# A change to a kernel

A Trainium2 kernel in raw Bass. Each change is traced through the code before it is run; then its result is given, and at the end why.

## The inputs

From the reference program:

~~~python
kernel_name = 'mk_gnn_resnorm_d4_gnn_r8_561e7b'
~~~

The reference program's inputs, by name, type and shape:

~~~text
x: float32 [12500, 16]
src: int32 [412500]
dst: int32 [412500]
edge_attr_16: float32 [412500, 16]
edge_type_8: int32 [412500]
L0_gnn_edge_emb: float32 [8, 256]
L0_gnn_w_ih: float32 [48, 16]
L0_gnn_w_hh: float32 [48, 16]
L0_gnn_b_ih: float32 [48]
L0_gnn_b_hh: float32 [48]
L1_gnn_We: float32 [16, 256]
L1_gnn_be: float32 [256]
L1_gnn_bias: float32 [16]
L2_gnn_W1: float32 [8, 16, 16]
L2_gnn_root1: float32 [16, 16]
L2_gnn_b1: float32 [16]
L2_gnn_W2: float32 [8, 16, 16]
L2_gnn_root2: float32 [16, 16]
L2_gnn_b2: float32 [16]
L3_gnn_W1: float32 [64, 32]
L3_gnn_b1: float32 [64]
L3_gnn_W2: float32 [16, 64]
L3_gnn_b2: float32 [16]
~~~

## The kernel

This version passes the check below. Parts that the changes do not touch are left out, as marked.

~~~python
from contextlib import ExitStack, contextmanager
import concourse.bass as bass
import concourse.mybir as mybir
import numpy as np
F32, I32, BF16 = mybir.dt.float32, mybir.dt.int32, mybir.dt.bfloat16
F16, F8, I16 = mybir.dt.float16, mybir.dt.float8e4, mybir.dt.int16
ALU = mybir.AluOpType
ACT = mybir.ActivationFunctionType
AX = mybir.AxisListType
P = 128
N_NODES = 12500
N_EDGES = 412500
# ... lines 13 to 24 left out
Q = 4
QUADS = -(-BLOCKS // Q)
C = 5
SPARE = 3
FIFTH = 3277
RING = 8
# ... lines 31 to 34 left out
NT = GROUPS + 1
# ... lines 36 to 64 left out
    sb = lambda name, shape, dt=F32: ctx.enter_context(nc.sbuf_tensor(name, shape, dt))
# ... lines 66 to 74 left out
    m.upper_b = sb("upper_b", [P, P], BF16)
    m.ones_b = sb("ones_b", [P, P], BF16)
# ... lines 77 to 87 left out
    m.last = sb("last", [1, BLOCKS], I32)
# ... lines 89 to 108 left out
    sb = lambda name, shape, dt=F32: ctx.enter_context(nc.sbuf_tensor(name, shape, dt))
# ... lines 110 to 127 left out
def load_and_constants(nc, m, e, a, tables, rec, spills):
    with ExitStack() as ctx:
        sb = lambda name, shape, dt=F32: ctx.enter_context(nc.sbuf_tensor(name, shape, dt))
# ... lines 131 to 147 left out
        span = sb("span", [BLOCKS, 8])
        span_i = sb("span_i", [BLOCKS, 4], I32)
        odd = sb("odd", [1, 2], I32)
        need = sb("need", [1, QUADS, Q])
# ... lines 152 to 163 left out
        rows_ready, cols_in_psum, cols_taken, w0_in_psum, ends_ready, ends_in_psum, span_ready, span_in_psum = (
            sem(n) for n in ("rows_ready", "cols_in_psum", "cols_taken", "w0_in_psum", "ends_ready", "ends_in_psum",
# ... lines 166 to 168 left out
        with nc.Block() as block:
            @block.sync
            def _(sp):
# ... lines 172 to 183 left out
                whole = (BLOCKS - 1) * P
                sp.dma_start(m.x[:, 0:BLOCKS - 1, 0:D],
                             a["x"][0:whole, :].rearrange("(b p) f -> p b f", p=P)).then_inc(x_in, 16)
                sp.dma_start(m.x[0:LAST_NODES, BLOCKS - 1, 0:D], a["x"][whole:N_NODES, :]).then_inc(x_in, 16)
# ... lines 188 to 191 left out
                for r in rec:
                    sp.dma_start(r[0:SLOTS, :].rearrange("(b p j) f -> p b (j f)", p=P, j=NT),
                                 wide_zero[:, :].unsqueeze(1).to_broadcast([P, QUADS, NT * RW])).then_inc(zeroed, 16)
                    n += 1
                for spill in spills:
                    w = spill.shape[1]
                    sp.dma_start(spill.rearrange("(b p) f -> p b f", p=P),
                                 wide_zero[:, 0:w].unsqueeze(1).to_broadcast([P, BLOCKS + 1, w])).then_inc(zeroed, 16)
# ... lines 200 to 202 left out
            def small_loads():
# ... lines 204 to 232 left out
                for p in range(3):
                    for side in range(2):
                        at = (3 * side + p) * (D + 1)
                        for n in range(2):
                            part = (n + side) % 2
# ... lines 238 to 280 left out
            def _(pe):
                pe.wait_ge(consts_made, 4)
                with pe.Fori(0, LOAD_GROUPS) as j:
                    pe.wait_ge(rows_ready, j + 1)
# ... lines 285 to 301 left out
            def _(dve):
                v = nc.vector
                count = [0]
                def link(ins):
                    count[0] += 1
                    ins.then_inc(dve_step, 1)
                    dve.wait_ge(dve_step, count[0])
# ... lines 309 to 322 left out
                with dve.Fori(0, LOAD_GROUPS) as j:
# ... lines 324 to 326 left out
                    last.then_inc(rows_ready, 1)
# ... lines 328 to 336 left out
                link(v.tensor_tensor(has2[:, :, :], per_tile(tmax), per_block(m.first), ALU.is_ge))
# ... lines 338 to 343 left out
                v.tensor_copy(m.w0a[:, 0:3 * D], ps_w[:, :])
                dve.wait_ge(ends_in_psum, 1)
                link(v.tensor_reduce(span[:, 0:2], ps_e[0:BLOCKS, :, :], AX.X, ALU.max))
                link(v.tensor_scalar(span[:, 2:3], span[:, 1:2], -1.0, T_BIG, ALU.mult, ALU.add))
                link(v.tensor_scalar(span[:, 2:3], span[:, 2:3], float(REAL_TILES - 1), None, ALU.min))
                link(v.tensor_scalar(span[:, 0:1], span[:, 0:1], float(REAL_TILES), None, ALU.min))
                link(v.tensor_tensor(span[:, 3:4], span[:, 0:1], span[:, 2:3], ALU.subtract))
# ... lines 351 to 360 stand in the diff
                v.tensor_copy(start_tile[:, :, :].rearrange("a n q -> a (n q)")[:, 0:BLOCKS], ps_s[0:1, 1, 0:BLOCKS])
                link(v.tensor_copy(need[:, :, :].rearrange("a n q -> a (n q)")[:, 0:BLOCKS], ps_s[0:1, 2, 0:BLOCKS]))
                v.memset(sofar[0][:, 0:1], 0.0)
                link(v.tensor_reduce(sofar[0][:, 1:QUADS + 1], need[:, :, :], AX.X, ALU.max))
                link(v.tensor_scalar(limit[:, :], sofar[0][:, 1:QUADS + 1], -float(C), float(TILES - C), ALU.mult, ALU.add))
                v.tensor_tensor(m.quad_tile0[:, :, :], start_tile[:, :, :],
                                limit[:, :].unsqueeze(2).to_broadcast([1, QUADS, Q]), ALU.min)
# ... lines 368 to 410 left out
                link(v.tensor_copy(m.upper_b[:, :], m.upper[:, :]))
                v.memset(m.ones_b[:, :], 1.0)
def sort_pass(nc, m, e, attr, rec, lines, stream, tail):
    with ExitStack() as ctx:
        sb = lambda n, shape, dt=F32: ctx.enter_context(nc.sbuf_tensor(f"sort_{n}", shape, dt))
        pb = lambda n, shape: ctx.enter_context(nc.psum_tensor(f"sort_{n}", shape, F32))
        sem = ctx.enter_context(stage_semaphores(nc, "sort"))
        ring = sb("ring", [P, RING, Q, C, RW])
        idx = sb("idx", [P, RING, Q, C], I32)
        keys = sb("keys", [P, RING, Q, C])
        key_bias = sb("key_bias", [P, QUADS, Q])
        hot_all = sb("hot", [P, 2, 2, Q // 2 * (C + 1) * NT], BF16)
        hots_of = hot_all.rearrange("p a w (q c g) -> p a w q c g", q=Q // 2, c=C + 1)
        row_first = sb("row_first", [P, QUADS])
        row = sb("row", [P, NT])
        base = sb("base", [P, Q, NT])
        before = sb("before", [P, Q, C, NT])
        rank, off, inside, here, slot, away, part, whole, over = (
            sb(n, [P, Q, C]) for n in ("rank", "off", "inside", "here", "slot", "away", "part", "whole", "over"))
        late_wide = sb("late", [P, Q * (C + 1)], BF16)
        late_of = late_wide.rearrange("p (q c) -> p q c", q=Q)
        late = late_of[:, :, 0:C]
        late_base = sb("late_base", [P, Q])
        none = sb("none", [P, Q, C], I32)
        trash = sb("trash", [P, Q, C])
        recb = sb("recb", [P, 2, NT, RW])
        cols = sb("cols", [P, 2, 2, 3, NT], F16)
        square = sb("square", [P, 2, NT])
        cols_t = sb("cols_t", [3 * NT, 2, P], F16)
        rows = [sb(f"rows{h}", [3, NT, 2, P], F16) for h in range(2)]
        window = sb("window", [3, SPREAD + 1, P], F16)
# ... lines 442 to 452 left out
        hi1 = [ends_room[:, hi_at + h * SORT_SHARE * BLOCKS:hi_at + (h + 1) * SORT_SHARE * BLOCKS]
               .rearrange("p (t n) -> p t n", n=BLOCKS) for h in range(2)]
        HALF = Q // 2
        ps_count = pb("ps_count", [P, 2, 2, 512])
        ps_sums = ps_count[:, :, :, 0:HALF * (C + 1) * NT].rearrange("p a w (q c g) -> p a w q c g", q=HALF, c=C + 1)
        ps_before = ps_sums[:, :, :, :, 0:C, :]
        ps_total = ps_sums[:, :, :, :, C, :]
        ps_late_all = pb("ps_late", [P, 512])
        ps_cols = ps_late_all[0:3 * NT, P:3 * P].rearrange("p (w n) -> p w n", w=2)
        ps_late_sums = ps_late_all[:, 0:Q * (C + 1)].rearrange("p (q c) -> p q c", q=Q)
        ps_late = ps_late_sums[:, :, 0:C]
        ps_late_total = ps_late_sums[:, :, C]
        ps_rows = pb("ps_rows", [P, 2, 4, P])
        ps_hist = pb("ps_hist", [P, 512])
# ... lines 467 to 479 stand in the diff
        landed = [m.dma_sem(f"sort_landed{k}") for k in range(2)]
# ... lines 481 to 487 stand in the diff
        SEL_T = SPREAD * ROW_GROUPS
        GROUPS_ALL = SEL_T + ROW_GROUPS
        MIDDLE = SPREAD * P // 2
        def quad_range(eng, n):
            i0 = eng.value_load(m.quad_steps[0:1, bass.ds(n, 1)], min_val=0, max_val=1 << 20)
            i1 = eng.value_load(m.quad_steps[0:1, bass.ds(n + 1, 1)], min_val=1, max_val=1 << 20)
            return i0, i1
# ... lines 495 to 497 left out
        def all_steps(eng):
            i0 = eng.value_load(m.quad_steps[0:1, QUADS:QUADS + 1], min_val=1, max_val=1 << 20)
            i1 = eng.value_load(m.quad_steps[0:1, QUADS + 1:QUADS + 2], min_val=RING, max_val=1 << 20)
            return i0, i1
# ... lines 502 to 505 left out
        def place_of(i):
            return bass.ds(i & (RING - 1), 1)
# ... lines 508 to 514 left out
        with nc.Block() as block:
            @block.sync
            def _(sp):
                edges = attr.rearrange("(t p) f -> p t f", p=P)
                def load_attrs(n):
                    i0, i1 = quad_range(sp, n)
                    t0 = first_tiles(sp, n)
                    with sp.Fori(i0, i1) as i:
                        sp.wait_ge(attr_in, i * (16 * Q))
                        sp.sem_inc(sp_passed, 1)
                        sp.wait_ge(scattered, i + 1)
                        sp.sem_inc(sp_passed, 1)
                        for q in range(Q):
                            sp.dma_start(ring[:, place_of(i), q, :, 0:D].squeeze(1),
                                         edges[:, tiles(t0[q] + local(i, i0) * C, C), :]).then_inc(attr_in, 16)
                def load_records(b, n, q):
                    sp.wait_ge(rec_in, b * 16)
                    sp.sem_inc(sp_passed, 1)
                    sp.wait_ge(built, b + 1)
                    sp.sem_inc(sp_passed, 1)
# ... lines 535 to 537 left out
                def lay_rows(b, h):
                    sp.wait_ge(cols_taken, b + 1)
                    sp.sem_inc(sp_passed, 1)
                    sp.wait_ge(rows_ready, b * GROUPS_ALL + GROUPS_ALL)
                    sp.sem_inc(sp_passed, 1)
                    sp.dma_start(lines[h].rearrange("r j w n -> (r j) w n"), cols_t[:, :, :]).then_inc(lines_out, 16)
                    sp.wait_ge(lines_out, b * 16 + 16)
                    sp.sem_inc(sp_passed, 1)
                    sp.dma_start(rows[h][0:3, :, :, :], lines[h]).then_inc(rows_in[h], 16)
                def store(b, h):
                    sp.wait_ge(built, b + 1 + 2)
                    sp.sem_inc(sp_passed, 1)
                    sp.wait_ge(rows_taken, b * GROUPS_ALL + GROUPS_ALL + 2)
                    sp.sem_inc(sp_passed, 1)
                    sp.wait_ge(stored, b * 32 + 64)
                    sp.sem_inc(sp_passed, 1)
                    sp.dma_start(stream[bass.ds(b, 1), :, :].squeeze(0), made[:, h, 0:ST_CODE // 2]).then_inc(stored, 16)
                    sp.dma_start(tail[bass.ds(b, 1), :, :].squeeze(0), made[:, h, ST_CODE // 2:]).then_inc(stored, 16)
                def move_blocks(n, blocks):
                    _, i1 = quad_range(sp, n)
                    sp.wait_ge(scattered, i1 + RING)
                    sp.sem_inc(sp_passed, 1)
# ... lines 560 to 574 left out
                i0, i1 = all_steps(sp)
                with sp.Fori(i0, i1) as i:
                    sp.wait_ge(attr_in, i * (16 * Q))
                    sp.sem_inc(sp_passed, 1)
                    sp.wait_ge(scattered, i + 1)
                    sp.sem_inc(sp_passed, 1)
                    for q in range(Q):
                        sp.dma_start(ring[:, place_of(i), q, :, 0:D].squeeze(1), edges[:, 0:C, :]).then_inc(attr_in, 16)
# ... lines 583 to 591 left out
            def _(pool):
                _, end = all_steps(pool)
                with pool.Fori(0, end, RING) as u:
                    for s in range(RING):
                        pool.wait_ge(fields_ready, u + s + 1)
                        pool.sem_inc(passed, 1)
                        pool.wait_ge(attr_in, u * (16 * Q) + (s + 1) * (16 * Q))
                        pool.sem_inc(passed, 1)
                        pool.wait_ge(idx_ready, u + s + 1)
                        pool.sem_inc(passed, 1)
                        for c in range(C):
                            at = s * C + c
                            pool.wait_ge(landed[at & 1], u * (16 * Q * C // 2) + (at >> 1) * (16 * Q))
                            if c == 1:
                                pool.sem_inc(scattered, 1)
                            else:
                                pool.sem_inc(passed, 1)
# ... lines 609 to 612 left out
                for k in range(2):
                    pool.wait_ge(landed[k], end * (16 * Q * C // 2))
                    pool.sem_inc(passed, 1)
                pool.sem_inc(scattered, 1)
            @block.scalar
            def _(act):
                act.sem_inc(scattered, RING - 1)
                act.wait_ge(ring_made, READY)
                def make_keys(n, i, tile, t0):
# ... lines 622 to 624 left out
                    last.then_inc(keys_ready, 1)
                def prepare(n):
                    i0, i1 = quad_range(act, n)
                    t0 = first_tiles(act, n)
                    act.wait_ge(scattered, i0 + 1)
                    if not isinstance(n, int):
                        act.wait_ge(hot_made, i0 + n)
                    make_keys(n, i0, 0, t0)
                    with act.Fori(i0, i1) as i:
                        for q in range(Q):
                            now = tiles(t0[q] + local(i, i0) * C, C)
                            last = nc.scalar.copy(ring[:, place_of(i), q, :, D + 1:D + 5].squeeze(1), e.fields[:, now, :])
                        last.then_inc(fields_ready, 1)
                        act.wait_ge(scattered, i + 2)
                        make_keys(n, i + 1, local(i + 1, i0) * C, t0)
                def pads():
                    i0, i1 = all_steps(act)
                    with act.Fori(i0, i1) as i:
                        act.wait_ge(scattered, i + 1)
                        nc.scalar.copy(ring[:, place_of(i), 0, :, D + 1:D + 5].squeeze(1), e.fields[:, 0:C, :]).then_inc(fields_ready, 1)
# ... lines 645 to 648 left out
                def take_rows(b, h):
                    act.wait_ge(stored, b * 32 + 32)
                    act.sem_inc(act_passed, 1)
                    now = hots(h)
                    by_window = now[:, 0:GROUPS * SPREAD * P].rearrange("p (j k n) -> p j k n", k=SPREAD, n=P)
                    for n in range(GROUPS_ALL):
                        w, first, count = tiles_of(n)
                        act.wait_ge(rows_ready, b * GROUPS_ALL + (n + 1 + 2 * GROUPS_ALL))
# ... lines 657 to 666 left out
                        nc.scalar.activation(out, row_bank(n)[:, 0:count, :], ACT.Relu, bias=window_bias[:, w:w + 1],
                                             saturate=False).then_inc(rows_taken, 1)
# ... lines 669 to 683 left out
            def _(pe):
                mm = nc.tensor.matmul
                def count(a):
                    now = bass.ds(a & 1, 1)
                    pe.wait_ge(hot_made, a + 1)
                    pe.wait_ge(taken, a + 1)
                    for w in range(2):
                        mm(ps_count[:, now, w, 0:HALF * (C + 1) * NT].squeeze(1), m.upper_b[:, :],
                           hot_all[:, now, w, :].squeeze(1), start=True, stop=False, skip_group_check=True)
                        for d in range(1, C + 1):
                            last = mm(ps_sums[:, now, w, :, d:C + 1, :].squeeze(1), m.ones_b[:, :],
                                      hots_of[:, now, w, :, 0:C + 1 - d, :].squeeze(1), start=False, stop=d == C,
                                      skip_group_check=True)
                    last.then_inc(counted, 1)
                def count_late(i):
                    pe.wait_ge(late_made, i + 1)
                    mm(ps_late_all[:, 0:Q * (C + 1)], m.upper_b[:, :], late_wide[:, :], start=True, stop=False, skip_group_check=True)
                    for d in range(1, C + 1):
                        last = mm(ps_late_sums[:, :, d:C + 1], m.ones_b[:, :], late_of[:, :, 0:C + 1 - d], start=False,
                                  stop=d == C, skip_group_check=True)
                    last.then_inc(late_counted, 1)
                def one_quad(n, b):
# ... lines 706 to 712 stand in the diff
                    pe.wait_ge(codes_made, b + 1)
                    pe.wait_ge(cols_taken, b)
                    for what in range(2):
                        last = mm(ps_cols[:, what, :], cols[:, h, what, :, :].rearrange("p r j -> p (r j)"), m.ident_h[:, :],
                                  start=True, stop=True, skip_group_check=True)
                    last.then_inc(cols_turned, 1)
                def spread(b, h, turns):
                    pe.wait_ge(rows_in[h], turns * 16 + 16)
                    pe.sem_inc(pe_passed, 1)
                    for n in range(GROUPS_ALL):
                        w, first, count = tiles_of(n)
                        what = int(w >= SPREAD)
                        pe.wait_ge(rows_taken, b * GROUPS_ALL + max(n - len(row_banks) + 3, 2))
# ... lines 726 to 729 left out
                        last.then_inc(rows_ready, 1)
# ... lines 731 to 740 left out
                pe.sem_inc(rows_ready, 2 * GROUPS_ALL)
# ... lines 742 to 753 left out
                        turn_cols(b + 1, (b + 1) & 1)
                    spread(b, b & 1, b >> 1)
                    count_sources(b, b & 1)
                mm(hist, m.zeros[:, 0:P], m.zeros[:, 0:BLOCKS], start=False, stop=True, skip_group_check=True)\
                    .then_inc(hist_done, 1)
            @block.vector
            def _(dve):
                v = nc.vector
                v.memset(hot_all[:, :, :, :], 0.0)
                v.memset(late_wide[:, :], 0.0)
                v.memset(ring[:, :, :, :, :], 1.0).then_inc(ring_made, 1)
                v.memset(late_base[:, :], float(SLOTS)).then_inc(ring_made, 1)
                v.memset(zero_rec[:, :], 0.0).then_inc(ring_made, 1)
                for c in range(C):
                    spare = SPARE - 1 if c == C - 1 else c & 1
                    for made_of in (trash, none):
                        v.tensor_scalar(made_of[:, :, c], m.trash_row[:, :].to_broadcast([P, Q]), float(spare * P), None,
                                        ALU.add).then_inc(ring_made, 1)
                v.tensor_scalar(row_first[:, :], m.first[:, 0:QUADS], float(NT), None, ALU.mult).then_inc(ring_made, 1)
                for q in range(Q):
                    v.tensor_scalar(key_bias[:, :, q], m.minus_first[:, 0:QUADS], 3.0 * NT, -float(q * P * NT), ALU.mult, ALU.add)\
                        .then_inc(ring_made, 1)
                laid = [0]
                def link(ins):
                    laid[0] += 1
                    ins.then_inc(line_made, 1)
                    dve.wait_ge(line_made, laid[0])
# ... lines 781 to 795 left out
                dve.sem_inc(counted, 2)
                dve.sem_inc(taken, 2)
                dve.sem_inc(rows_taken, 2)
                dve.sem_inc(built, 2)
                def find(i, n):
                    a = i + n
                    now = bass.ds(a & 1, 1)
                    dve.wait_ge(counted, a + 1)
                    dve.wait_ge(keys_ready, a + 1)
                    shape = [P, Q, C, NT]
# ... lines 806 to 812 stand in the diff
                    done = [0]
                    def made_one(ins):
                        done[0] += 1
                        ins.then_inc(step, 1)
                        return done[0]
                    def need(number):
                        dve.wait_ge(step, number)
                    dve.wait_ge(counted, a + 3)
                    halves = lambda x: x.rearrange("p (w q) c g -> p w q c g", w=2)
                    for w in range(2):
                        n_before = made_one(v.tensor_tensor(
                            halves(before[:, :, :, :])[:, w, :, :, :], ps_before[:, now, w, :, :, :].squeeze(1),
                            base[:, w * HALF:(w + 1) * HALF, :].unsqueeze(2).to_broadcast([P, HALF, C, NT]), ALU.add))
                    n_off = made_one(v.tensor_scalar(off[:, :, :], my_keys, row[:, 0:1], None, ALU.subtract))
                    need(n_before)
                    v.tensor_tensor(base[:, :, :].rearrange("p (w q) g -> p w q g", w=2),
                                    base[:, :, :].rearrange("p (w q) g -> p w q g", w=2),
                                    ps_total[:, now, :, :, :].squeeze(1), ALU.add).then_inc(taken, 1)
                    n_mine = made_one(v.tensor_tensor(before[:, :, :, :], before[:, :, :, :],
                                                      hots_of[:, now, :, :, 0:C, :].squeeze(1)
                                                      .rearrange("p w q c g -> p (w q) c g"), ALU.mult))
                    need(n_off)
                    n_inside = made_one(v.tensor_scalar(inside[:, :, :], off[:, :, :], 0.0, None, ALU.is_ge))
                    need(n_mine)
                    n_rank = made_one(v.tensor_reduce(rank[:, :, :], before[:, :, :, :], AX.X, ALU.add))
# ... lines 838 to 843 stand in the diff
                    need(n_slot)
                    need(n_here)
                    n_away = made_one(v.tensor_tensor(away[:, :, :], slot[:, :, :], trash[:, :, :], ALU.subtract))
                    need(n_away)
# ... lines 848 to 867 stand in the diff
                    dve.wait_ge(idx_ready, i0)
                    v.memset(base[:, :, :], 0.0)
                    v.tensor_scalar(row[:, :], m.iota[:, 0:NT], row_first[:, bass.ds(n, 1)], None, ALU.add)\
# ... lines 871 to 879 stand in the diff
                    dve.wait_ge(ends_summed, b + 1)
                    dve.sem_inc(dve_passed, 1)
                    for k, (out, w) in enumerate(((hi1, BLOCKS), (lo1, P))):
                        shape = [P, SORT_SHARE, w]
                        last = v.tensor_tensor(out[h], sources[:, h, k, :].unsqueeze(2).to_broadcast(shape),
                                               m.iota[:, 0:w].unsqueeze(1).to_broadcast(shape), ALU.is_equal, saturate=False)
                    last.then_inc(ends_made, 1)
                def columns(b, h):
# ... lines 888 to 890 left out
                    v.tensor_scalar(x[:, 0, :], recb[:, h, :, D + 1:D + 2].squeeze(2), -float(MIDDLE), None, ALU.add)
# ... lines 892 to 897 left out
                    v.tensor_tensor(cols[:, h, :, 1, :], square[:, :, :], cols[:, h, :, 0, :], ALU.subtract).then_inc(codes_made, 1)
                def build(b, h):
                    now = hots(h)
# ... lines 901 to 916 left out
                    dve.wait_ge(codes_made, b + 1)
                    dve.sem_inc(built, 1)
# ... lines 919 to 926 left out
                i0, i1 = all_steps(dve)
                with dve.Fori(i0, i1) as i:
                    dve.wait_ge(scattered, i + 1)
                    v.tensor_copy(idx[:, place_of(i), :, :].squeeze(1), none[:, :, :])\
                        .then_inc(idx_ready, 1)
# ... lines 932 to 956 left out
def spill_pass(nc, m, name, rec, table, sums, wide, by_attr):
    cols = wide * D + (0 if by_attr else TYPES)
    with ExitStack() as ctx:
        sb = lambda n, shape, dt=F32: ctx.enter_context(nc.sbuf_tensor(f"{name}_{n}", shape, dt))
# ... lines 961 to 969 left out
        place = sb("place", [P, 1])
# ... lines 971 to 974 left out
        src_ready, turned, same_made, outer_made, sums_ready, place_made, out_ready, step, passed = (
# ... lines 976 to 978 left out
        def count(eng):
            return [0] + [eng.value_load(m.spill[0:1, q:q + 1], min_val=1, max_val=TILES * Q) for q in range(1, Q + 1)]
        def total(eng):
            return eng.value_load(m.spill[0:1, Q:Q + 1], min_val=1, max_val=TILES * Q)
        with nc.Block() as block:
            @block.sync
            def _(sp):
                n = count(sp)
                for q in range(Q):
                    with sp.Fori(n[q], n[q + 1]) as i:
                        sp.wait_ge(out_ready, i + 1)
                        sp.sem_inc(passed, 1)
# ... lines 991 to 993 left out
            def _(pool):
                n = total(pool)
                with pool.Fori(0, n) as i:
                    pool.wait_ge(src_ready, i + 1)
                    pool.sem_inc(passed, 1)
# ... lines 999 to 1003 left out
                    pool.sem_inc(passed, 1)
# ... lines 1005 to 1028 left out
            def _(dve):
# ... lines 1030 to 1033 left out
                with dve.Fori(0, n) as i:
# ... lines 1035 to 1051 left out
                    v.tensor_tensor(place[:, :], recs[:, D + 2:D + 3], place[:, :], ALU.add).then_inc(place_made, 1)
                    dve.wait_ge(landed, i * 16 + 16)
                    kinds = recs[:, 0:AW] if by_attr else outer[:, cols - TYPES:cols]
                    v.tensor_tensor(outer[:, 0:wide * D].rearrange("p (w f) -> p w f", f=D),
                                    kinds.unsqueeze(2).to_broadcast([P, wide, D]),
                                    xg[:, :].unsqueeze(1).to_broadcast([P, wide, D]), ALU.mult).then_inc(outer_made, 1)
def kind_pass(nc, m, name, stream, spilled, layer, by_count=None, count=False, weights=(), width=D):
# ... lines 1059 to 1061 left out
    with ExitStack() as ctx:
        sb = lambda n, shape, dt=F32: ctx.enter_context(nc.sbuf_tensor(f"{name}_{n}", shape, dt))
# ... lines 1064 to 1084 left out
        (gathered, taken, expanded, added, finished, own_made, own_turned, turned_out, multiplied,
         step, passed, rows_ready, pe_passed, dve_passed, act_passed) = (
            sem(n) for n in ("gathered", "taken", "expanded", "added", "finished", "own_made", "own_turned", "turned_out",
# ... lines 1088 to 1091 left out
        with nc.Block() as block:
            @block.sync
            def _(sp):
# ... lines 1095 to 1105 left out
                def next_block(b, b2, h):
                    for q in range(BATCHES):
                        sp.wait_ge(gathered, b * BATCHES + q + 1)
                        sp.sem_inc(passed, 1)
                        load_hot(b2, q)
                        sp.wait_ge(expanded, b * BATCHES + q + 3)
                        sp.sem_inc(passed, 1)
                        load_kind(b2, q)
                        sp.wait_ge(added, b * BATCHES + q + 3)
                        sp.sem_inc(passed, 1)
# ... lines 1116 to 1137 left out
            def _(pe):
                mm = nc.tensor.matmul
                def gather(b, q, h):
                    now = hots(hot[q])
# ... lines 1142 to 1155 left out
                def scatter(b, q, h):
                    now = hots(sel[q])
# ... lines 1158 to 1167 left out
                def turn(b):
# ... lines 1169 to 1277 left out
def attr_pass(nc, m, name, stream, rec, spilled, weights):
# ... lines 1279 to 1281 left out
    with ExitStack() as ctx:
        sb = lambda n, shape, dt=F32: ctx.enter_context(nc.sbuf_tensor(f"{name}_{n}", shape, dt))
# ... lines 1284 to 1295 left out
        away = sb("away", [P, share, BLOCKS + P], BF16)
# ... lines 1297 to 1313 left out
        with nc.Block() as block:
# ... lines 1315 to 1338 left out
            def _(pool):
                g = nc.gpsimd
                with nc.Fori(0, BLOCKS, 2, engines=[pool.engine], hint_back_edge=True) as pair:
                    b = nc.s_assert_within(pair, 0, BLOCKS - 2, skip_runtime_bounds_check_because=EVEN)
                    for h in range(2):
                        now = bass.ds((b + h) * share + first_tile, share)
# ... lines 1345 to 1348 left out
            def _(pe):
                mm = nc.tensor.matmul
                def histogram(b, h):
                    pe.wait_ge(hist_made, b + 3)
                    for n in range(share):
                        last = mm(hist[:, :], ends1[h][:, n, BLOCKS:], ends1[h][:, n, 0:BLOCKS], start=False, stop=False,
                                  skip_group_check=True)
                    last.then_inc(hist_summed, 1)
                def gather(b, q, h):
                    now = hots(h)
# ... lines 1359 to 1380 left out
                def turn(b):
# ... lines 1382 to 1412 left out
                mm(hist[:, :], m.zeros[:, 0:P], m.zeros[:, 0:BLOCKS], start=False, stop=True,
                   skip_group_check=True).then_inc(multiplied, 1)
# ... lines 1415 to 1494 left out
        step = sem("step")
# ... lines 1496 to 1510 left out
def node_pass(nc, m, name, body, table_out=None):
    with ExitStack() as ctx:
        sb = lambda n, shape, dt=F32: ctx.enter_context(nc.sbuf_tensor(f"{name}_{n}", shape, dt))
# ... lines 1514 to 1516 left out
        step, to_act, from_act, x_ready = (sem(n) for n in ("step", "to_act", "from_act", "x_ready"))
        x_out = m.dma_sem(f"{name}_x_out")
        asked = []
        with nc.Block() as block:
            @block.vector
            def _(dve):
                v = nc.vector
                count = [0]
                def link(ins):
                    count[0] += 1
                    ins.then_inc(step, 1)
                    dve.wait_ge(step, count[0])
# ... lines 1529 to 1556 left out
def relu_pass(nc, m, table_out):
    h_ready, h_out = m.dma_sem("h_ready"), m.dma_sem("h_out")
    with nc.sbuf_tensor("h_keep", [P, BLOCKS, D], F32) as keep, nc.Block() as block:
# ... lines 1560 to 1573 left out
        step, to_act, from_act = (sem(n) for n in ("step", "to_act", "from_act"))
# ... lines 1575 to 1599 left out
def spill_sheaf_pass(nc, m, rec, table, sums):
    with ExitStack() as ctx:
        sb = lambda n, shape, dt=F32: ctx.enter_context(nc.sbuf_tensor(f"x4_{n}", shape, dt))
# ... lines 1603 to 1606 left out
        idx = sb("idx", [P, 2], I32)
# ... lines 1608 to 1619 left out
        part = sb("part", [P, 2, D])
# ... lines 1621 to 1623 left out
        place = sb("place", [P, 2])
# ... lines 1625 to 1631 left out
        ones_made, ids_ready, idx_ready, turned, x_ready, hid_in_psum, hid_ready, v_ready, same_made, msg_made, sums_ready, \
            place_made, out_ready, step, passed = (
# ... lines 1634 to 1636 left out
        LINKS = 17
        def total(eng):
            return eng.value_load(m.spill[0:1, Q:Q + 1], min_val=1, max_val=TILES * Q)
        with nc.Block() as block:
# ... lines 1641 to 1668 left out
            def _(pe):
                mm, tr = nc.tensor.matmul, nc.tensor.transpose
# ... lines 1671 to 1704 left out
            def _(dve):
# ... lines 1706 to 1709 left out
                with nc.Fori(0, n, engines=[dve.engine], hint_back_edge=True) as i:
                    done = [0]
                    def link(ins):
                        done[0] += 1
                        ins.then_inc(step, 1)
                        dve.wait_ge(step, i * LINKS + done[0])
# ... lines 1716 to 1754 left out
def slot_sheaf_pass(nc, m, stream, tail):
    K3 = 3 * (D + 1)
    BT = 8
    NB = NT // BT
    SUB = 4
    NS = NT // SUB
    SET = (0, 1, 2, 0, 1)
    with ExitStack() as ctx:
        sb = lambda n, shape, dt=F32: ctx.enter_context(nc.sbuf_tensor(f"sheaf_{n}", shape, dt))
# ... lines 1764 to 1792 left out
        part = sb("part", [P, BT, 2, D])
# ... lines 1794 to 1812 left out
        LINKS = 10
# ... lines 1814 to 1820 left out
        with nc.Block() as block:
# ... lines 1822 to 1935 left out
            def _(pe):
                mm = nc.tensor.matmul
                def turn(s_all, s):
                    q, first = s >> 1, (s & 1) * SUB
                    now, own_side = hots(gather[q]), side[s // (NS // 2)]
# ... lines 1941 to 1967 left out
                def reflect(s_all, s, n):
                    pe.wait_ge(hid_ready, s_all + 1)
                    if not s & 1:
                        pe.wait_ge(v_taken, n)
                        mm(ps_v, m.ones_b[0:3, :], bias8[0:3, :, :].rearrange("p k c -> p (k c)"), start=True, stop=False,
                           skip_group_check=True)
                    for c in range(SUB):
                        at = ((s & 1) * SUB + c) * 2 * D
                        last = mm(ps_v[:, at:at + 2 * D], hid[s & 1][:, c * P:(c + 1) * P], m.w3v[:, :], start=False, stop=True,
                                  skip_group_check=True)
                    last.then_inc(hid_read, 1)
                def scatter(n, q, b):
                    now = hots(sel[q])
                    pe.wait_ge(split_ready, n + 1)
                    pe.wait_ge(hot_ready, n + 1)
                    if q == 0:
                        pe.wait_ge(finished, b + 1)
                        mm(acc_bank[:, 0:6 * D], m.zeros[:, 0:P], m.zeros[:, 0:6 * D], start=True, stop=False,
                           skip_group_check=True)
                    pe.sem_inc(pe_passed, 1)
                    parts, now_t = msg3[SET[q]], hot_t[SET[q]]
                    for c in range(BT):
                        j = q * BT + c
                        mm(acc, now[:, c * P:(c + 1) * P], parts[:, :, c, 0, :], start=False, stop=False,
                           skip_group_check=True)
# ... lines 1993 to 2001 left out
                def all_sums(start):
                    for n, bank in enumerate(by_src + [acc_bank]):
                        for c in range(2):
                            last = mm(bank[:, c * 256:(c + 1) * 256], m.zeros[:, 0:P], m.zeros[:, 0:256], start=start, stop=not start,
                                      skip_group_check=True)
# ... lines 2007 to 2042 left out
            def _(dve):
                v = nc.vector
                made = [0]
                def link(ins):
                    made[0] += 1
                    ins.then_inc(parts_made, 1)
                    dve.wait_ge(parts_made, made[0])
# ... lines 2050 to 2097 left out
                def compute(n, k):
                    done = [0]
# ... lines 2100 to 2103 left out
                    def need(number):
                        dve.wait_ge(step, n * LINKS + number + 3)
# ... lines 2106 to 2159 left out
def last_nodes(nc, m, sums, out):
    with ExitStack() as ctx:
        part = [ctx.enter_context(nc.sbuf_tensor(f"part{k}", [P, BLOCKS, D], F32)) for k in range(2)]
# ... lines 2163 to 2180 left out
        with nc.Block() as block:
            @block.sync
            def _(sp):
                whole = (BLOCKS - 1) * P
# ... lines 2185 to 2283 left out
~~~

## The check

Each version is built for the chip and then run in the instruction-level simulator with its race detector on. The run must end, and the outputs must be finite and agree with the reference within bounds. A version can fail by a data race, a semaphore race, a deadlock, NaN or inf, wrong values, a read of memory that it has not written, or a refusal by the build. The simulator fills memory that was never written with NaN and refuses most reads of bytes that still belong to an earlier tile.

## Change 1, to the kernel above

~~~diff
--- before.py
+++ after.py
@@ -351,10 +351,10 @@
                 link(v.tensor_scalar(span_i[:, 0:1], span[:, 3:4], float(G - 1), 1.0, ALU.add, ALU.max))
                 link(v.tensor_scalar(span_i[:, 1:2], span_i[:, 0:1], G.bit_length() - 1, None, ALU.arith_shift_right))
                 v.tensor_scalar(span[:, 4:5], span_i[:, 1:2], 2.0, None, ALU.max)
-                link(v.tensor_scalar(span_i[:, 2:3], span[:, 3:4], float(C - 1), float(C), ALU.add, ALU.max))
+                link(v.tensor_scalar(span_i[:, 2:3], span[:, 3:4], float(C - 1), 2.0 * C, ALU.add, ALU.max))
                 link(v.tensor_scalar(span_i[:, 2:3], span_i[:, 2:3], FIFTH, None, ALU.mult))
                 link(v.tensor_scalar(span_i[:, 2:3], span_i[:, 2:3], 14, None, ALU.arith_shift_right))
-                v.memset(need[:, :, :], 1.0)
+                v.memset(need[:, :, :], 2.0)
                 v.memset(start_tile[:, :, :], 0.0)
                 v.tensor_copy(span[:, 5:6], span_i[:, 2:3]).then_inc(span_ready, 1)
                 dve.wait_ge(span_in_psum, 1)
@@ -467,13 +467,13 @@
         hist = ps_hist[:, 0:BLOCKS]
         row_banks = [ps_rows.rearrange("p w k n -> p (w k) n")]
         row_banks += [ps_count[:, a, :, :].rearrange("p w (k n) -> p (w k) n", n=P) for a in range(2)]
-        (keys_ready, fields_ready, idx_ready, scattered, hot_made, counted, taken, late_made, late_counted, step,
+        (keys_ready, fields_ready, idx_ready, scattered, hot_made, counted, taken, late_made, late_counted, step, late_step,
          rows_ready, rows_taken, codes_made, built, passed, sp_passed, base_made, ring_made, spill_made,
          dve_passed, pe_passed, act_passed, x_made, squares_made, kinds_made, cols_turned, cols_taken, line_made,
          sources_taken, ends_made, ends_summed, hist_done) = (
             sem(n) for n in (
                 "keys_ready", "fields_ready", "idx_ready", "scattered", "hot_made", "counted", "taken", "late_made",
-                "late_counted", "step", "rows_ready", "rows_taken", "codes_made", "built", "passed", "sp_passed",
+                "late_counted", "step", "late_step", "rows_ready", "rows_taken", "codes_made", "built", "passed", "sp_passed",
                 "base_made", "ring_made", "spill_made", "dve_passed", "pe_passed",
                 "act_passed", "x_made", "squares_made", "kinds_made", "cols_turned", "cols_taken", "line_made",
                 "sources_taken", "ends_made", "ends_summed", "hist_done"))
@@ -481,7 +481,8 @@
         attr_in, rec_in, lines_out, stored, wiped = (
             m.dma_sem(f"sort_{n}") for n in ("attr_in", "rec_in", "lines_out", "stored", "wiped"))
         rows_in = [m.dma_sem(f"sort_rows_in{h}") for h in range(2)]
-        LINKS = 14
+        LINKS = 11
+        LATE_LINKS = 3
         READY = 5 + 2 * C + Q
         WIDE = 8
         ROW_GROUPS = NT // WIDE
@@ -706,7 +707,9 @@
                     i0, i1 = quad_range(pe, n)
                     pe.wait_ge(rows_taken, b * GROUPS_ALL + 2)
                     count(i0 + n)
-                    with pe.Fori(i0, i1) as i:
+                    count(i0 + n + 1)
+                    count_late(i0)
+                    with pe.Fori(i0 + 1, i1) as i:
                         count(i + n + 1)
                         count_late(i)
                 def turn_cols(b, h):
@@ -806,7 +809,20 @@
                     v.tensor_tensor(hots_of[:, now, :, :, 0:C, :].squeeze(1).rearrange("p w q c g -> p (w q) c g"),
                                     keys[:, place_of(i), :, :].squeeze(1).unsqueeze(3).to_broadcast(shape),
                                     row[:, :].unsqueeze(1).unsqueeze(1).to_broadcast(shape), ALU.is_equal).then_inc(hot_made, 1)
-                def place(i, n):
+                def place_late(i):
+                    dve.wait_ge(late_counted, i + 1)
+                    v.tensor_tensor(over[:, :, :], ps_late, late_base[:, :].unsqueeze(2).to_broadcast([P, Q, C]), ALU.add)\
+                        .then_inc(late_step, 1)
+                    dve.wait_ge(late_step, 1)
+                    v.tensor_tensor(over[:, :, :], over[:, :, :], slot[:, :, :], ALU.subtract).then_inc(late_step, 1)
+                    v.tensor_tensor(late_base[:, :], late_base[:, :], ps_late_total, ALU.add)
+                    dve.wait_ge(late_step, 2)
+                    v.tensor_tensor(over[:, :, :], over[:, :, :], late[:, :, :], ALU.mult).then_inc(late_step, 1)
+                    dve.wait_ge(late_step, LATE_LINKS)
+                    dve.wait_ge(scattered, i + 1)
+                    dve.sem_inc(late_step, -LATE_LINKS)
+                    v.tensor_tensor(idx[:, place_of(i), :, :].squeeze(1), whole[:, :, :], over[:, :, :], ALU.add).then_inc(idx_ready, 1)
+                def place(i, n, before_it):
                     a = i + n
                     now = bass.ds(a & 1, 1)
                     my_keys = keys[:, place_of(i), :, :].squeeze(1)
@@ -838,6 +854,8 @@
                     need(n_inside)
                     n_here = made_one(v.scalar_tensor_tensor(here[:, :, :], off[:, :, :], float(NT), inside[:, :, :],
                                                              ALU.is_lt, ALU.mult))
+                    if before_it is not None:
+                        place_late(before_it)
                     need(n_rank)
                     v.tensor_scalar(late[:, :, :], rank[:, :, :], float(P), None, ALU.is_ge).then_inc(late_made, 1)
                     n_slot = made_one(v.scalar_tensor_tensor(slot[:, :, :], rank[:, :, :], float(NT), my_keys, ALU.mult, ALU.add))
@@ -848,20 +866,8 @@
                     n_part = made_one(v.tensor_tensor(part[:, :, :], away[:, :, :], here[:, :, :], ALU.mult))
                     need(n_part)
                     n_whole = made_one(v.tensor_tensor(whole[:, :, :], part[:, :, :], trash[:, :, :], ALU.add))
-                    dve.wait_ge(late_counted, i + 1)
-                    n_over = made_one(v.tensor_tensor(over[:, :, :], ps_late,
-                                                      late_base[:, :].unsqueeze(2).to_broadcast([P, Q, C]), ALU.add))
-                    need(n_over)
-                    n_over = made_one(v.tensor_tensor(over[:, :, :], over[:, :, :], slot[:, :, :], ALU.subtract))
-                    v.tensor_tensor(late_base[:, :], late_base[:, :], ps_late_total, ALU.add)
-                    need(n_over)
-                    n_over = made_one(v.tensor_tensor(over[:, :, :], over[:, :, :], late[:, :, :], ALU.mult))
-                    need(n_over)
                     need(n_whole)
-                    dve.wait_ge(scattered, i + 1)
                     dve.sem_inc(step, -LINKS)
-                    v.tensor_tensor(idx[:, place_of(i), :, :].squeeze(1), whole[:, :, :], over[:, :, :], ALU.add)\
-                        .then_inc(idx_ready, 1)
                     assert done[0] == LINKS, done
                 def one_quad(n):
                     i0, i1 = quad_range(dve, n)
@@ -871,9 +877,12 @@
                         .then_inc(base_made, 1)
                     dve.wait_ge(base_made, n + 1)
                     find(i0, n)
-                    with dve.Fori(i0, i1) as i:
+                    find(i0 + 1, n)
+                    place(i0, n, None)
+                    with dve.Fori(i0 + 1, i1) as i:
                         find(i + 1, n)
-                        place(i, n)
+                        place(i, n, i - 1)
+                    place_late(i1 - 1)
                     dve.sem_inc(taken, 1)
                 def split_sources(b, h):
                     dve.wait_ge(sources_taken, b + 1)
~~~

### Trace

1. The hunks, in order.
- Hunk 1: the floor in `span_i[:, 2:3]` goes from `float(C)` to `2.0 * C`; the `need` memset goes from 1.0 to 2.0.
- Hunks 2 and 3: new semaphore `late_step`; `LINKS` 14 to 11; `LATE_LINKS = 3`.
- Hunk 4 (TensorE): the first trip is peeled, `count(i0 + n + 1)` and `count_late(i0)`, and the loop starts at `i0 + 1`. It touches `ps_count`, `ps_late_all`, `counted`, `late_counted`.
- Hunks 5 to 7 (VectorE): the tail of `place` moves into `place_late(i)`, called inside the next `place`. It touches `over`, `slot`, `late`, `whole`, `late_base`, `idx`, `step`, `late_step`, `idx_ready`.
- Hunk 8: the VectorE first trip is peeled and `place_late(i1 - 1)` follows the loop.

2. Can the shortened loops be empty? The value is `max(span + 4, 10) * 3277 >> 14`. The floor gives 32770 >> 14 = 2, since 32768 is 2 × 16384. A span of 11 gives 15 × 3277 = 49155 >> 14 = 3. The padding columns of `need` hold 2.0. Every quad therefore has at least 2 steps and `Fori(i0 + 1, i1)` runs at least once. `limit` is `TILES - C * steps`, built from the same `need`, so the tile window follows the larger count. The lines that turn `sofar` into `m.quad_steps` are left out.

3. Do the `step` links still add up? Before: `n_before` twice, `n_off`, `n_mine`, `n_inside`, `n_rank`, `n_here`, `n_slot`, `n_away`, `n_part`, `n_whole` make 11, plus three `n_over` make 14. Three moved out, so 11 equals `LINKS`. `need(n_whole)` waits for 11 before `dve.sem_inc(step, -LINKS)`, so the decrement lands on the full count. `late_step` goes 1, 2, 3, is waited at each value, and returns to 0 after `wait_ge(late_step, LATE_LINKS)`.

4. Does TensorE see the same counts? Its order is unchanged: `count(a)`, `count(a + 1)`, `count_late(i0)`, and so on. With n = 0 and i0 = 0, `counted` and `taken` start at 2. `find(0)` and `find(1)` raise `hot_made` to 2, so `count(0)` and `count(1)` run. `place(0)` waits `counted >= 3`, then raises `taken` to 3 and `late_made` to 1. `count_late(0)` runs and `late_counted` is 1.

5. Is there a wait cycle in trip i = 1? `find(2)` needs `counted >= 3`, met, and `keys_ready >= 3`. ScalarE makes those keys after `act.wait_ge(scattered, i + 2)` = 3, and `scattered` starts at `RING - 1` = 7. `place(1)` needs `counted >= 4`, met by `count(1)`. `place_late(0)` needs `late_counted >= 1`, met. For a middle trip, i = 9: `find(10)` needs `scattered >= 11`, four GpSimd increments, one per step at `c == 1`, so `idx_ready >= 4`; VectorE has written indices through step 7, so `idx_ready` is 8. At the last trip, `place_late(i1 - 1)` needs `late_counted >= i1`; TensorE reaches it after `count(i1 + n)`, whose `hot_made` comes from `find(i1)` and whose `taken` came earlier. The next quad's `dve.wait_ge(idx_ready, i0)` is met by that final call. No cycle forms.

6. Can `count_late(i)` write the `ps_late_all` bank while `place_late(i - 1)` reads it? TensorE waits `late_made >= i + 1`, raised by the `late` instruction of `place(i)`. The two PSUM readers are the first `over` add and the `late_base` update. The `late_base` update carries no semaphore, but the `over * late` product queued behind it is waited at `late_step` 3 before the `late` write is issued. The Trainium skill, "PSUM — Partial Sum Buffer", states that the VectorE queue is strict FIFO and that an increment attached to an engine instruction fires on completion. The increment of `late_made` comes after both reads. In the old code the same instruction lay the same way before a waited product. This closes on `wait_ge(late_step, LATE_LINKS)`.

7. Do `slot`, `late` and `whole` still hold step i − 1 when `place_late(i - 1)` reads them? The call stands before `need(n_rank)`, ahead of all three writes of `place(i)`.
- `slot` and `whole` of step i − 1 completed under `need(n_slot)` and `need(n_whole)`.
- `late` of step i − 1 completed before `late_made`, then `late_counted`, which `place_late` waits for.
- The new `late` and `slot` writes come after the wait at `late_step` 3, which covers their last readers.
Values match the old order: `over = (ps_late + late_base - slot) * late`, `idx = whole + over`.

8. Is the `idx` instruction's read of `whole` ordered before the next write of `whole`? The `idx` add increments only `idx_ready`, which VectorE does not wait on inside the loop. After it come `late`, `slot`, `away`, `part`, and the `whole` write follows `need(n_slot)`, `need(n_away)`, `need(n_part)`: waits on the completion of instructions queued after the `idx` add. The Trainium skill, "VectorE: DVE Perf Modes", warns that an unguarded read right behind a write on that engine sees stale data, and says a semaphore or one intervening operation removes it. Here the hazard is write after read, with three completed waits between. The next write of `over` is a full trip later, behind many such waits.

9. Is `late_base` fresh for its next read? The update in `place_late(i - 1)` is followed by the waited product, then the rest of `place(i)`. The shortest path is at quad end: `place_late(i1 - 2)`, remainder of `place(i1 - 1)` with four `need` waits, then `place_late(i1 - 1)`. There `whole` is covered by `need(n_whole)` directly before. The reader of `late_base` after all quads (`spill_made`) is in lines left out; it follows the same final sequence as before.

10. Is the ring slot of `idx` free? `place_late(i)` keeps `dve.wait_ge(scattered, i + 1)` before writing `idx[:, place_of(i)]`, with its own argument, so the guard for slot i & 7 is unchanged. `keys` and `hots_of` reads stay in `place(i)` at their old position relative to `find`. Operands are the old ones: one PSUM input per instruction.

11. Resources: one more semaphore, against the 256 on the core (the Trainium skill, "Trainium Kernel Development and Optimization"), of which some are reserved. `stage_semaphores` is left out, so the total cannot be formed. The expressions `i - 1`, `i1 - 1`, `i0 + 1` are new register values; `place_of` masks them with 7, so the slice stays in 0 to 7.

12. Weighing: counts agree, no cycle appears, and each moved read precedes the overwriting write under a wait. The riskiest new access is the `idx` add reading `whole` with no direct wait, closed by `need(n_slot)` through `need(n_part)`; next is the `late_base` read of `ps_late_total`, closed at `late_step` 3. The forecast is a pass, with a data race report as the leading alternative.

Verdict before the run: it passes the check (chance of passing: 80 in 100).

### Result

The version passed the check. It also gave the right result on a Trainium2 chip.

## Why change 1 passed

A near version failed with a data race:

~~~text
PsumBankConflict: PSUM bank conflict (core 0): DVE READ(sort_ps_late) and the earlier PE WRITE(sort_ps_late) both use PSUM bank 4, partitions 0-31, and nothing orders them: the earlier instruction is PE instruction #133 and engine DVE is only synchronized with PE instructions through #115.
Prior Instruction I-3487 :  PE Matmult out=[dt.float32@sort_ps_late_set:R[PE_tmp_3485][[512, 128], [6, 4]]] in=[dt.bfloat16@sort_late_set:R[PE_tmp_3446][[48, 128], [6, 4]], dt.bfloat16@ones_b_set:[[128, 128], [1, 128]]] start_tensor_calc=False stop_tensor_calc=True tile_size=(128, 128) tile_position=(0, 0)  update:S[sort_late_counted]++1
[cut]
~~~

From that version to this one (the hunks that bear on the fault; 2 others are left out):

~~~diff
--- before.py
+++ after.py
@@ -460,6 +460,7 @@
         ps_late_all = pb("ps_late", [P, 512])
         ps_cols = ps_late_all[0:3 * NT, P:3 * P].rearrange("p (w n) -> p w n", w=2)
-        ps_late_wide = ps_late_all[:, 0:2 * Q * (C + 1)].rearrange("p (h n) -> p h n", h=2)
-        ps_late_sums = ps_late_wide.rearrange("p h (q c) -> p h q c", q=Q)
+        ps_late_sums = ps_late_all[:, 0:Q * (C + 1)].rearrange("p (q c) -> p q c", q=Q)
+        ps_late = ps_late_sums[:, :, 0:C]
+        ps_late_total = ps_late_sums[:, :, C]
         ps_rows = pb("ps_rows", [P, 2, 4, P])
         ps_hist = pb("ps_hist", [P, 512])
@@ -698,10 +699,8 @@
                 def count_late(i):
                     pe.wait_ge(late_made, i + 1)
-                    now = bass.ds(i & 1, 1)
-                    mm(ps_late_wide[:, now, :].squeeze(1), m.upper_b[:, :], late_wide[:, now, :].squeeze(1), start=True, stop=False,
-                       skip_group_check=True)
+                    mm(ps_late_all[:, 0:Q * (C + 1)], m.upper_b[:, :], late_wide[:, :], start=True, stop=False, skip_group_check=True)
                     for d in range(1, C + 1):
-                        last = mm(ps_late_sums[:, now, :, d:C + 1].squeeze(1), m.ones_b[:, :],
-                                  late_of[:, now, :, 0:C + 1 - d].squeeze(1), start=False, stop=d == C, skip_group_check=True)
+                        last = mm(ps_late_sums[:, :, d:C + 1], m.ones_b[:, :], late_of[:, :, 0:C + 1 - d], start=False,
+                                  stop=d == C, skip_group_check=True)
                     last.then_inc(late_counted, 1)
                 def one_quad(n, b):
@@ -811,9 +810,20 @@
                                     keys[:, place_of(i), :, :].squeeze(1).unsqueeze(3).to_broadcast(shape),
                                     row[:, :].unsqueeze(1).unsqueeze(1).to_broadcast(shape), ALU.is_equal).then_inc(hot_made, 1)
-                def place(i, n):
+                def place_late(i):
+                    dve.wait_ge(late_counted, i + 1)
+                    v.tensor_tensor(over[:, :, :], ps_late, late_base[:, :].unsqueeze(2).to_broadcast([P, Q, C]), ALU.add)\
+                        .then_inc(late_step, 1)
+                    dve.wait_ge(late_step, 1)
+                    v.tensor_tensor(over[:, :, :], over[:, :, :], slot[:, :, :], ALU.subtract).then_inc(late_step, 1)
+                    v.tensor_tensor(late_base[:, :], late_base[:, :], ps_late_total, ALU.add)
+                    dve.wait_ge(late_step, 2)
+                    v.tensor_tensor(over[:, :, :], over[:, :, :], late[:, :, :], ALU.mult).then_inc(late_step, 1)
+                    dve.wait_ge(late_step, LATE_LINKS)
+                    dve.wait_ge(scattered, i + 1)
+                    dve.sem_inc(late_step, -LATE_LINKS)
+                    v.tensor_tensor(idx[:, place_of(i), :, :].squeeze(1), whole[:, :, :], over[:, :, :], ALU.add).then_inc(idx_ready, 1)
+                def place(i, n, before_it):
                     a = i + n
                     now = bass.ds(a & 1, 1)
-                    turn = bass.ds(i & 1, 1)
-                    late, slot, whole = late_of[:, turn, :, 0:C].squeeze(1), slots[:, turn, :, :].squeeze(1), wholes[:, turn, :, :].squeeze(1)
                     my_keys = keys[:, place_of(i), :, :].squeeze(1)
                     done = [0]
@@ -845,32 +855,19 @@
                     n_here = made_one(v.scalar_tensor_tensor(here[:, :, :], off[:, :, :], float(NT), inside[:, :, :],
                                                              ALU.is_lt, ALU.mult))
+                    if before_it is not None:
+                        place_late(before_it)
                     need(n_rank)
-                    v.tensor_scalar(late, rank[:, :, :], float(P), None, ALU.is_ge).then_inc(late_made, 1)
-                    n_slot = made_one(v.scalar_tensor_tensor(slot, rank[:, :, :], float(NT), my_keys, ALU.mult, ALU.add))
+                    v.tensor_scalar(late[:, :, :], rank[:, :, :], float(P), None, ALU.is_ge).then_inc(late_made, 1)
+                    n_slot = made_one(v.scalar_tensor_tensor(slot[:, :, :], rank[:, :, :], float(NT), my_keys, ALU.mult, ALU.add))
                     need(n_slot)
                     need(n_here)
-                    n_away = made_one(v.tensor_tensor(away[:, :, :], slot, trash[:, :, :], ALU.subtract))
+                    n_away = made_one(v.tensor_tensor(away[:, :, :], slot[:, :, :], trash[:, :, :], ALU.subtract))
                     need(n_away)
                     n_part = made_one(v.tensor_tensor(part[:, :, :], away[:, :, :], here[:, :, :], ALU.mult))
                     need(n_part)
-                    n_whole = made_one(v.tensor_tensor(whole, part[:, :, :], trash[:, :, :], ALU.add))
+                    n_whole = made_one(v.tensor_tensor(whole[:, :, :], part[:, :, :], trash[:, :, :], ALU.add))
                     need(n_whole)
                     dve.sem_inc(step, -LINKS)
                     assert done[0] == LINKS, done
-                def place_late(i):
-                    turn = bass.ds(i & 1, 1)
-                    late, slot, whole = late_of[:, turn, :, 0:C].squeeze(1), slots[:, turn, :, :].squeeze(1), wholes[:, turn, :, :].squeeze(1)
-                    dve.wait_ge(late_counted, i + 1)
-                    v.tensor_tensor(over[:, :, :], ps_late_sums[:, turn, :, 0:C].squeeze(1),
-                                    late_base[:, :].unsqueeze(2).to_broadcast([P, Q, C]), ALU.add).then_inc(late_step, 1)
-                    dve.wait_ge(late_step, 1)
-                    v.tensor_tensor(over[:, :, :], over[:, :, :], slot, ALU.subtract).then_inc(late_step, 1)
-                    v.tensor_tensor(late_base[:, :], late_base[:, :], ps_late_sums[:, turn, :, C].squeeze(1), ALU.add)
-                    dve.wait_ge(late_step, 2)
-                    v.tensor_tensor(over[:, :, :], over[:, :, :], late, ALU.mult).then_inc(late_step, 1)
-                    dve.wait_ge(late_step, LATE_LINKS)
-                    dve.wait_ge(scattered, i + 1)
-                    dve.sem_inc(late_step, -LATE_LINKS)
-                    v.tensor_tensor(idx[:, place_of(i), :, :].squeeze(1), whole, over[:, :, :], ALU.add).then_inc(idx_ready, 1)
                 def one_quad(n):
                     i0, i1 = quad_range(dve, n)
@@ -882,9 +879,8 @@
                     find(i0, n)
                     find(i0 + 1, n)
-                    place(i0, n)
+                    place(i0, n, None)
                     with dve.Fori(i0 + 1, i1) as i:
                         find(i + 1, n)
-                        place(i, n)
-                        place_late(i - 1)
+                        place(i, n, i - 1)
                     place_late(i1 - 1)
                     dve.sem_inc(taken, 1)
~~~

The weakest place is `ps_late_all = pb("ps_late", [P, 512])`: 512 fp32, one bank, written by `count_late(i)` and read twice in `place_late(i - 1)`. The Trainium skill, "PSUM — Partial Sum Buffer", states that two engines on one bank and quadrant collide even at different columns; the message applies the same rule.

This version holds through the position of `place_late(before_it)`: it stands before `need(n_rank)` and the `late` write that raises `late_made`. TensorE starts `count_late(i)` only after `pe.wait_ge(late_made, i + 1)`. By then `dve.wait_ge(late_step, LATE_LINKS)` has seen the product queued behind both PSUM reads complete. In the other direction, `dve.wait_ge(late_counted, i + 1)` holds the reads until the matmuls end.

The near version ran `place(i, n)` and then `place_late(i - 1)`. `late_made` had already released `count_late(i)`, while VectorE waited only for `late_counted >= i`. Its halves by `i & 1`, 24 columns each in `ps_late_wide`, shared the bank. The message names I-3487, the closing matmul that updates `sort_late_counted`, in bank 4; the only VectorE reads of that tensor in the printed lines are the two in `place_late`. That version on a chip: not run. This one gave the right result there.

The trace in hindsight. Step 6 decided it: both PSUM reads finish before `late_made` rises. Step 12 ranked that access second, behind `whole`; the near version failed on a VectorE read of that bank.

Step 2 is false in "`limit` is `TILES - C * steps`": the line adds `float(TILES - C)`, so `limit` is `TILES - C * (steps + 1)`; it is still built from the same `need`. Step 8 is false in "a full trip later": at quad end `place_late(i1 - 1)` writes `over` right after the remainder of `place(i1 - 1)`, behind `need(n_whole)`. Step 9 is false in "four `need` waits": there are six, on `n_rank`, `n_slot`, `n_here`, `n_away`, `n_part`, `n_whole`.

Steps 2 (`m.quad_steps`), 9 (`spill_made`) and 11 (`stage_semaphores`) rested on left-out lines. The result settles them for these inputs: the extra semaphore was built, the run ended, and the outputs agreed.

To carry over. When a VectorE read of a matmul result is deferred by one loop step, check that it completes before the increment that releases the next matmul into that bank. Alternating column halves inside one 2 KiB bank does not separate the two engines.
